# Layer norm's inverse standard deviation moved from the Scalar engine to the Vector engine in all four norms

A Trainium2 kernel in raw Bass, reviewed for correctness before it was run.

## The reference

~~~python
import numpy as np
import jax
import jax.numpy as jnp
def _softmax(x, axis=-1):
    return jax.nn.softmax(x, axis=axis)
def _gelu(x):
    return jax.nn.gelu(x, approximate=True)
def _silu(x):
    return jax.nn.silu(x)
def _sigmoid(x):
    return jax.nn.sigmoid(x)
def _layernorm(x, axis=-1, eps=1e-05):
    m = jnp.mean(x, axis=axis, keepdims=True)
    v = jnp.var(x, axis=axis, keepdims=True)
    return (x - m) / jnp.sqrt(v + eps)
def _scatter_add(tgt, idx, src, axis=0):
    return tgt.at[idx].add(src)
def _segment_sum(src, seg, n):
    return jax.ops.segment_sum(src, seg, n)
kernel_name = 'mk_gnn_resnorm_d4_gnn_r64_e3e996'
def setup_inputs(seed: int=0):
    np.random.seed(seed)
    _w = jnp.asarray
    def _rec_inputs():
        import jax
        import jax.numpy as jnp
        _gk = jax.random.key(seed)
        x = -0.0004402 + 1 * jax.random.normal(jax.random.fold_in(_gk, 1), (100000, 16), jnp.float32)
        src = jax.random.randint(jax.random.fold_in(_gk, 2), (50000,), 0, 100000, jnp.int32)
        dst = jnp.minimum((100000 * jax.random.uniform(jax.random.fold_in(_gk, 3), (50000,)) ** 2.0).astype(jnp.int32), 99999)
        _o = jnp.argsort(dst, stable=True)
        src = src[_o]
        dst = dst[_o]
        edge_attr_16 = -3.57403e-05 + 0.999761 * jax.random.normal(jax.random.fold_in(_gk, 12), (50000, 16), jnp.float32)
        edge_type_8 = jax.random.randint(jax.random.fold_in(_gk, 14), (50000,), 0, 8, jnp.int32)
        return (x, src, dst, edge_attr_16, edge_type_8)
    x, src, dst, edge_attr_16, edge_type_8 = _rec_inputs()
    def _L0_gnn_setup():
        import jax, jax.numpy as jnp
        import numpy as np
        N_NODES = 30000
        N_EDGES = 300000
        IN_FEATS = 16
        OUT_FEATS = 16
        EDGE_DIM = 16
        key = jax.random.key(seed)
        ks = jax.random.split(key, 8)
        feat = jax.random.normal(ks[0], (N_NODES, IN_FEATS), dtype=jnp.float32)
        efeat = jax.random.normal(ks[1], (N_EDGES, EDGE_DIM), dtype=jnp.float32)
        W_msg = jax.random.normal(ks[2], (EDGE_DIM, IN_FEATS * OUT_FEATS), dtype=jnp.float32) * 0.1
        b_msg = jnp.zeros((IN_FEATS * OUT_FEATS,), dtype=jnp.float32)
        W_attn = jax.random.normal(ks[3], (EDGE_DIM, IN_FEATS * OUT_FEATS), dtype=jnp.float32) * 0.1
        b_attn = jnp.zeros((IN_FEATS * OUT_FEATS,), dtype=jnp.float32)
        src = jax.random.randint(ks[4], (N_EDGES,), 0, N_NODES, dtype=jnp.int32)
        dst = jax.random.randint(ks[5], (N_EDGES,), 0, N_NODES, dtype=jnp.int32)
        return {'feat': feat, 'efeat': efeat, 'W_msg': W_msg, 'b_msg': b_msg, 'W_attn': W_attn, 'b_attn': b_attn, 'src': src, 'dst': dst}
    _L0_gnn_all = _L0_gnn_setup()
    _L0_gnn_in = {k: v for k, v in _L0_gnn_all.items() if k in ('W_msg', 'b_msg', 'W_attn', 'b_attn')}
    del _L0_gnn_all
    def _L1_gnn_setup():
        import jax, jax.numpy as jnp
        import numpy as np
        N_NODES = 50000
        N_EDGES = 12500
        D = 16
        key = jax.random.key(seed)
        k1, k2, k3, k4 = jax.random.split(key, 4)
        x = jax.random.normal(k1, (N_NODES, D), dtype=jnp.float32)
        edge_index = jax.random.randint(k2, (2, N_EDGES), 0, N_NODES, dtype=jnp.int64)
        W_tp = jax.random.normal(k3, (D, D, D), dtype=jnp.float32) * (1.0 / D)
        weight = jax.random.normal(k4, (D, D), dtype=jnp.float32) * 0.01
        bias = jnp.zeros((D,), dtype=jnp.float32)
        return {'x': x, 'edge_index': edge_index, 'W_tp': W_tp, 'weight': weight, 'bias': bias}
    _L1_gnn_all = _L1_gnn_setup()
    _L1_gnn_in = {k: v for k, v in _L1_gnn_all.items() if k in ('W_tp', 'weight', 'bias')}
    del _L1_gnn_all
    def _L2_gnn_setup():
        import jax, jax.numpy as jnp
        import numpy as np
        N_NODES = 3125
        N_EDGES = 50000
        F_IN = 16
        N_CLASSES = 16
        def _gin_conv(x, src, dst, eps, wa, ba, wb, bb, n_nodes):
            agg = jax.ops.segment_sum(x[src], dst, num_segments=n_nodes)
            h = (1.0 + eps) * x + agg
            h = jax.nn.relu(h @ wa + ba) @ wb + bb
            return h
        key = jax.random.key(seed)
        ks = jax.random.split(key, 8)
        s = 1.0 / np.sqrt(F_IN)
        return {'x': jax.random.normal(ks[0], (N_NODES, F_IN), dtype=jnp.float32), 'edge_index': jax.random.randint(ks[1], (2, N_EDGES), 0, N_NODES, dtype=jnp.int32), 'eps1': jnp.zeros((), dtype=jnp.float32), 'w1a': jax.random.normal(ks[2], (F_IN, 16), dtype=jnp.float32) * s, 'b1a': jnp.zeros((16,), dtype=jnp.float32), 'w1b': jax.random.normal(ks[3], (16, 16), dtype=jnp.float32) * 0.25, 'b1b': jnp.zeros((16,), dtype=jnp.float32), 'eps2': jnp.zeros((), dtype=jnp.float32), 'w2a': jax.random.normal(ks[4], (16, N_CLASSES), dtype=jnp.float32) * 0.25, 'b2a': jnp.zeros((N_CLASSES,), dtype=jnp.float32), 'w2b': jax.random.normal(ks[5], (N_CLASSES, N_CLASSES), dtype=jnp.float32) * 0.25, 'b2b': jnp.zeros((N_CLASSES,), dtype=jnp.float32)}
    _L2_gnn_all = _L2_gnn_setup()
    _L2_gnn_in = {k: v for k, v in _L2_gnn_all.items() if k in ('eps1', 'w1a', 'b1a', 'w1b', 'b1b', 'eps2', 'w2a', 'b2a', 'w2b', 'b2b')}
    del _L2_gnn_all
    def _L3_gnn_setup():
        import jax, jax.numpy as jnp
        import numpy as np
        N_NODES = 100000
        N_EDGES = 15625
        MSG_DIM = 16
        HID_DIM = 16
        N_EDGE_TYPE = 8
        key = jax.random.key(seed)
        ks = jax.random.split(key, 9)
        features = jax.random.normal(ks[0], (N_NODES, HID_DIM), dtype=jnp.float32)
        edge_src = jax.random.randint(ks[1], (N_EDGES,), 0, N_NODES, dtype=jnp.int32)
        edge_dst = jax.random.randint(ks[2], (N_EDGES,), 0, N_NODES, dtype=jnp.int32)
        edge_type = jax.random.randint(ks[3], (N_EDGES,), 0, N_EDGE_TYPE, dtype=jnp.int32)
        edge_emb = jax.random.normal(ks[4], (N_EDGE_TYPE, MSG_DIM * HID_DIM), dtype=jnp.float32) * 0.1
        s = 1.0 / np.sqrt(HID_DIM)
        w_ih = jax.random.uniform(ks[5], (3 * HID_DIM, MSG_DIM), minval=-s, maxval=s, dtype=jnp.float32)
        w_hh = jax.random.uniform(ks[6], (3 * HID_DIM, HID_DIM), minval=-s, maxval=s, dtype=jnp.float32)
        b_ih = jax.random.uniform(ks[7], (3 * HID_DIM,), minval=-s, maxval=s, dtype=jnp.float32)
        b_hh = jax.random.uniform(ks[8], (3 * HID_DIM,), minval=-s, maxval=s, dtype=jnp.float32)
        return {'features': features, 'edge_src': edge_src, 'edge_dst': edge_dst, 'edge_type': edge_type, 'edge_emb': edge_emb, 'w_ih': w_ih, 'w_hh': w_hh, 'b_ih': b_ih, 'b_hh': b_hh}
    _L3_gnn_all = _L3_gnn_setup()
    _L3_gnn_in = {k: v for k, v in _L3_gnn_all.items() if k in ('edge_emb', 'w_ih', 'w_hh', 'b_ih', 'b_hh')}
    del _L3_gnn_all
    return {'x': x, 'src': src, 'dst': dst, 'edge_attr_16': edge_attr_16, 'edge_type_8': edge_type_8, 'L0_gnn_W_msg': _L0_gnn_in['W_msg'], 'L0_gnn_b_msg': _L0_gnn_in['b_msg'], 'L0_gnn_W_attn': _L0_gnn_in['W_attn'], 'L0_gnn_b_attn': _L0_gnn_in['b_attn'], 'L1_gnn_W_tp': _L1_gnn_in['W_tp'], 'L1_gnn_weight': _L1_gnn_in['weight'], 'L1_gnn_bias': _L1_gnn_in['bias'], 'L2_gnn_eps1': _L2_gnn_in['eps1'], 'L2_gnn_w1a': _L2_gnn_in['w1a'], 'L2_gnn_b1a': _L2_gnn_in['b1a'], 'L2_gnn_w1b': _L2_gnn_in['w1b'], 'L2_gnn_b1b': _L2_gnn_in['b1b'], 'L2_gnn_eps2': _L2_gnn_in['eps2'], 'L2_gnn_w2a': _L2_gnn_in['w2a'], 'L2_gnn_b2a': _L2_gnn_in['b2a'], 'L2_gnn_w2b': _L2_gnn_in['w2b'], 'L2_gnn_b2b': _L2_gnn_in['b2b'], 'L3_gnn_edge_emb': _L3_gnn_in['edge_emb'], 'L3_gnn_w_ih': _L3_gnn_in['w_ih'], 'L3_gnn_w_hh': _L3_gnn_in['w_hh'], 'L3_gnn_b_ih': _L3_gnn_in['b_ih'], 'L3_gnn_b_hh': _L3_gnn_in['b_hh']}
def reference(x, src, dst, edge_attr_16, edge_type_8, L0_gnn_W_msg, L0_gnn_b_msg, L0_gnn_W_attn, L0_gnn_b_attn, L1_gnn_W_tp, L1_gnn_weight, L1_gnn_bias, L2_gnn_eps1, L2_gnn_w1a, L2_gnn_b1a, L2_gnn_w1b, L2_gnn_b1b, L2_gnn_eps2, L2_gnn_w2a, L2_gnn_b2a, L2_gnn_w2b, L2_gnn_b2b, L3_gnn_edge_emb, L3_gnn_w_ih, L3_gnn_w_hh, L3_gnn_b_ih, L3_gnn_b_hh):
    import jax
    import jax.numpy as jnp
    def _L0_gnn_ref(feat, efeat, W_msg, b_msg, W_attn, b_attn, src, dst):
        import jax, jax.numpy as jnp
        import numpy as np
        N_NODES = 30000
        N_EDGES = 300000
        IN_FEATS = 16
        OUT_FEATS = 16
        EDGE_DIM = 16
        N, in_f = feat.shape
        E = efeat.shape[0]
        w_m = (efeat @ W_msg + b_msg).reshape(E, in_f, -1)
        w_a = (efeat @ W_attn + b_attn).reshape(E, in_f, -1)
        h_src = feat[src][:, :, None]
        e1 = w_m * h_src
        e2 = w_a * h_src
        seg_max = jax.ops.segment_max(e2, dst, num_segments=N)
        ex = jnp.exp(e2 - seg_max[dst])
        denom = jax.ops.segment_sum(ex, dst, num_segments=N)
        attn = ex / denom[dst]
        ft = jax.ops.segment_sum(e1 * attn, dst, num_segments=N)
        return ft.sum(axis=1)
    def _L1_gnn_ref(x, edge_index, W_tp, weight, bias):
        import jax, jax.numpy as jnp
        import numpy as np
        N_NODES = 50000
        N_EDGES = 12500
        D = 16
        row, col = (edge_index[0], edge_index[1])
        xr = x[row]
        xc = x[col]
        messages = jnp.einsum('eu,ev,uvw->ew', xr, xc, W_tp)
        out = jnp.zeros((x.shape[0], D), dtype=x.dtype).at[row].add(messages)
        return out @ weight.T + bias
    def _L2_gnn_ref(x, edge_index, eps1, w1a, b1a, w1b, b1b, eps2, w2a, b2a, w2b, b2b):
        import jax, jax.numpy as jnp
        import numpy as np
        N_NODES = 3125
        N_EDGES = 50000
        F_IN = 16
        N_CLASSES = 16
        def _gin_conv(x, src, dst, eps, wa, ba, wb, bb, n_nodes):
            agg = jax.ops.segment_sum(x[src], dst, num_segments=n_nodes)
            h = (1.0 + eps) * x + agg
            h = jax.nn.relu(h @ wa + ba) @ wb + bb
            return h
        src, dst = (edge_index[0], edge_index[1])
        n = x.shape[0]
        h = jax.nn.relu(_gin_conv(x, src, dst, eps1, w1a, b1a, w1b, b1b, n))
        h = _gin_conv(h, src, dst, eps2, w2a, b2a, w2b, b2b, n)
        return jax.nn.log_softmax(h, axis=1)
    def _L3_gnn_ref(features, edge_src, edge_dst, edge_type, edge_emb, w_ih, w_hh, b_ih, b_hh):
        import jax, jax.numpy as jnp
        import numpy as np
        N_NODES = 100000
        N_EDGES = 15625
        MSG_DIM = 16
        HID_DIM = 16
        N_EDGE_TYPE = 8
        n_nodes = features.shape[0]
        A = edge_emb[edge_type].reshape(-1, MSG_DIM, HID_DIM)
        h_src = features[edge_src]
        msg = jnp.einsum('emh,eh->em', A, h_src)
        m = jax.ops.segment_sum(msg, edge_dst, num_segments=n_nodes)
        gi = m @ w_ih.T + b_ih
        gh = features @ w_hh.T + b_hh
        i_r, i_z, i_n = jnp.split(gi, 3, axis=-1)
        h_r, h_z, h_n = jnp.split(gh, 3, axis=-1)
        r = jax.nn.sigmoid(i_r + h_r)
        z = jax.nn.sigmoid(i_z + h_z)
        n = jnp.tanh(i_n + r * h_n)
        h_new = (1.0 - z) * n + z * features
        return h_new
    edge_index = jnp.stack([src, dst])
    x = _layernorm(x + _L0_gnn_ref(x, edge_attr_16, L0_gnn_W_msg, L0_gnn_b_msg, L0_gnn_W_attn, L0_gnn_b_attn, src, dst), axis=-1)
    x = _layernorm(x + _L1_gnn_ref(x, edge_index, L1_gnn_W_tp, L1_gnn_weight, L1_gnn_bias), axis=-1)
    x = _layernorm(x + _L2_gnn_ref(x, edge_index, L2_gnn_eps1, L2_gnn_w1a, L2_gnn_b1a, L2_gnn_w1b, L2_gnn_b1b, L2_gnn_eps2, L2_gnn_w2a, L2_gnn_b2a, L2_gnn_w2b, L2_gnn_b2b), axis=-1)
    x = _layernorm(x + _L3_gnn_ref(x, src, dst, edge_type_8, L3_gnn_edge_emb, L3_gnn_w_ih, L3_gnn_w_hh, L3_gnn_b_ih, L3_gnn_b_hh), axis=-1)
    return x
_drawn_inputs = setup_inputs
def setup_inputs(seed=0):
    import zlib
    import numpy as np
    out = dict(_drawn_inputs(seed))
    spreads = {'L0_gnn_b_msg': (0.0, 0.1),
     'L0_gnn_b_attn': (0.0, 0.547),
     'L1_gnn_bias': (0.0, 0.1),
     'L2_gnn_b1a': (0.0, 0.277),
     'L2_gnn_b1b': (0.0, 0.1),
     'L2_gnn_b2a': (0.0, 0.1),
     'L2_gnn_b2b': (0.0, 0.1)}
    factors = {}
    for name, (base, spread) in spreads.items():
        noise = np.random.default_rng([zlib.crc32(name.encode()), seed]).standard_normal(out[name].shape)
        drawn = base * np.exp(spread * noise) if base else spread * noise
        out[name] = jnp.asarray(drawn.astype(out[name].dtype))
    for name, factor in factors.items():
        out[name] = (out[name] * factor).astype(out[name].dtype)
    return out
~~~

## The kernel before

This version passed the check below.

Parts that the change does not touch are left out, as marked.

~~~python
from contextlib import ExitStack
import concourse.bass as bass
from concourse import mybir
FP32 = mybir.dt.float32
BF16 = mybir.dt.bfloat16
I32 = mybir.dt.int32
FP16 = mybir.dt.float16
ALU = mybir.AluOpType
ACT = mybir.ActivationFunctionType
AX = mybir.AxisListType.X
P = 128
F = 16
N_NODES = 100000
N_EDGES = 50000
TYPES = 8
SLOTS = 56
NODE_TILE = P * SLOTS
NODE_TILES = -(-N_NODES // NODE_TILE)
NP = NODE_TILES * NODE_TILE
PACK = P // F
PACKS = SLOTS // PACK
W = SLOTS * F
ET = 512
TILES = -(-N_EDGES // ET)
EP = TILES * ET
SUB = ET // P
CH = 2
PARTS = 3
GJ = 7
G = GJ * P
GROUPS = EP // G
COLS = EP // P
BLOCK = P * PACK
BLOCKS = NP // BLOCK
SG = 8
SLOT_GROUPS = -(-(COLS + BLOCKS - 1) // (2 * SG)) * 2
TILE_GROUPS = COLS // SG
QUEUE = 4
SQ = -(-SLOT_GROUPS * SG // P)
SN = SQ * P
DST_PASSES = 3
LOOP_FROM, LOOP_TO, DEPTH = 6, TILES - 4, 5
CLEARS = (LOOP_TO - LOOP_FROM) // 2
CLEAR_SLOTS = -(-(NP + G) // (CLEARS * P))
TABLES = 3
AHEAD = 13
EXPAND_TO = SLOT_GROUPS - AHEAD - 1
CLEAR_ROWS = CLEAR_SLOTS * P
EPS = 1e-5
FAR = -1e30
C_ID, C_TRI, C_BLK, C_TRASH, C_IOTA, C_SELO = 0, 128, 128 + G, 136 + G, 136 + G + GJ, 144 + G + GJ
C_N = C_SELO + F
# ... lines 53 to 55 left out
A_N = 324
def build_program(nc, x, ef, wlog, repcon, src_t, dst_t, next_t, src_row, dst_row, prev_row, type_row, first_row,
# ... lines 58 to 60 left out
    with ctx:
        def sb(name, shape, dt=FP32):
            return ctx.enter_context(nc.sbuf_tensor(name, shape, dt))
        def sem(name):
            return ctx.enter_context(nc.semaphore(name))
        def pair(name):
            return [sem(name + "0"), sem(name + "1")]
        def dram(name, shape, dt=FP32):
            return nc.dram_tensor(name, shape, dt).ap()
# ... lines 70 to 84 left out
        UNIT, N_UNITS, N_ACC = 1024, 20, -(-(BLOCKS + 1) * P // 1024)
# ... lines 86 to 130 left out
        LONG = CH * (ET + 1)
# ... lines 132 to 152 left out
        vv = sb("vv", [P, W])
        xm = sb("xm", [P, W])
        st = sb("st", [P, 6, SLOTS])
        wbk = [sb(f"wb{k}", [P, 4 * F * F]) for k in range(2)]
        bd = [sb(f"bd{k}", [P, P]) for k in range(4)]
# ... lines 158 to 183 left out
        ps = [ctx.enter_context(nc.psum_tensor(f"ps{k}", [P, 1024], FP32)) for k in range(4)]
        ysl = [ps[3][:, 512 * b:512 * b + P] for b in range(2)]
        msg, io_p = ps[1][:, 0:P], ps[1][:, 512:512 + P]
        block = ctx.enter_context(nc.Block())
        cst_in, keys_in, zero_made, first_made = (sem(n) for n in ("cst_in", "keys_in", "zero_made", "first_made"))
        ft_zero, sums_zero = sem("ft_zero"), sem("sums_zero")
        k_same, k_far, k_m, k_idx = (sem(n) for n in ("k_same", "k_far", "k_m", "k_idx"))
        tables_out, next_in = sem("tables_out"), sem("next_in")
        w_tp, w_made, w_bias = sem("w_tp"), sem("w_made"), sem("w_bias")
        main_in, fidx_in = pair("main_in"), pair("fidx_in")
        xidx_in, x_gathered = sem("xidx_in"), sem("x_gathered")
        xT_ps, xT_sb, h_ps, h_sb, wa_ps, wm_ps = (sem(n) for n in ("xT_ps", "xT_sb", "h_ps", "h_sb", "wa_ps", "wm_ps"))
        e2_done, m_first, m_done, e1_done, w_done, r_done, p_first, q_first = (
            sem(n) for n in ("e2_done", "m_first", "m_done", "e1_done", "w_done", "r_done", "p_first", "q_first"))
        p_done, c_done, q_done, den_done, num_done, ln_done, inv_done, rat_done = (
            sem(n) for n in ("p_done", "c_done", "q_done", "den_done", "num_done", "ln_done", "inv_done", "rat_done"))
        split_done, casts = sem("split_done"), sem("casts")
        ft_ps, ft_sb = sem("ft_ps"), sem("ft_sb")
        ft_scattered = pair("ft_scattered")
        sum_in, rel_in, added = pair("sum_in"), pair("rel_in"), [sem(f"added{k}") for k in range(TABLES)]
        y_zero, blk_done, turned_done, expand_ps, masked_done, red_done, y_done_all = (
            sem(n) for n in ("y_zero", "blk_done", "turned_done", "expand_ps", "masked_done", "red_done", "y_done_all"))
        first_in, row_made, counted, v_shift, v_ones, v_n, v_t, v_b, v_idx = (
            sem(n) for n in ("first_in", "row_made", "counted", "v_shift", "v_ones", "v_n", "v_t", "v_b", "v_idx"))
        v_rows, v_rel, v_cast, v_turned, v_off, slots_done, offs_in, src_in, type_in = (
            sem(n) for n in ("v_rows", "v_rel", "v_cast", "v_turned", "v_off", "slots_done", "offs_in",
                             "src_in", "type_in"))
        d_gathered = [sem(f"d_gathered{q}") for q in range(QUEUE)]
        picked, tiles_ready, io_done, mask_done, y_copied = (
            sem(n) for n in ("picked", "tiles_ready", "io_done", "mask_done", "y_copied"))
        oneh_done, placed_done, slot_ps, acc_done = (
            sem(n) for n in ("oneh_done", "placed_done", "slot_ps", "acc_done"))
        kcf_done, eq_done, kdf_done, kmd_done, sidx_done, comb_ps, comb_sb = (
            sem(n) for n in ("kcf_done", "eq_done", "kdf_done", "kmd_done", "sidx_done", "comb_ps", "comb_sb"))
        tmask_done, zt_done, ztT_ps, ztT_sb, ym_ps, msg_done = (
            sem(n) for n in ("tmask_done", "zt_done", "ztT_ps", "ztT_sb", "ym_ps", "msg_done"))
        ACC_ZEROS = 1
        TYPES_DONE = TILE_GROUPS + TILE_GROUPS % 2
        def slot_sums(k, n):
            if k < DST_PASSES - 1:
                return ps[0] if n % 2 else ps[2]
            return ps[0] if n > TYPES_DONE and n % 2 else ps[2]
        node_in, late_in, stored = pair("node_in"), pair("late_in"), pair("stored")
        v_done, s_own, s_xm, s_sq, s_ve, s_sd, y_done = (
            sem(n) for n in ("v_done", "s_own", "s_xm", "s_sq", "s_ve", "s_sd", "y_done"))
        b_tps, b_tsb, b_ps, b_pool, b_z, b_zb = (
            sem(n) for n in ("b_tps", "b_tsb", "b_ps", "b_pool", "b_z", "b_zb"))
        b_read = [sem(f"b_read{k}") for k in range(4)]
        g_y, g_tps, g_tsb, g_hps, g_hsb, g_ops, g_o = (
            sem(n) for n in ("g_y", "g_tps", "g_tsb", "g_hps", "g_hsb", "g_ops", "g_o"))
        l_max, l_zc, l_ex, l_se, l_ln, l_t = (sem(n) for n in ("l_max", "l_zc", "l_ex", "l_se", "l_ln", "l_t"))
        u_tps, u_tsb, u_ps, u_g, u_sig, u_rh, u_in, u_n, u_zx, u_zd = (
            sem(n) for n in ("u_tps", "u_tsb", "u_ps", "u_g", "u_sig", "u_rh", "u_in", "u_n", "u_zx", "u_zd"))
        def static(i):
            return isinstance(i, int)
        def inside(i, c, n):
            return not static(i) or 0 <= 2 * i + c < n
        def later(i, c, least=0):
            return not static(i) or 2 * i + c >= least
        def landed(k, i, c):
            even = len(range(k, GJ, TABLES))
            both_groups = even + len(range((k - 1) % TABLES, GJ, TABLES))
            return (i + c // 2) * both_groups + c % 2 * even
        def table_of(n, j):
            return (j + n % 2) % TABLES
        def expand_steps(eng, step):
            steps(eng, step, 0, 2, EXPAND_TO // 2 * 2, GROUPS)
        def nth(i, c):
            return i + c // 2
        def steps(eng, step, first, loop_from, loop_to, last):
            for t in range(first, loop_from):
                step(0, t)
            with eng.Fori(loop_from // 2, loop_to // 2) as i:
                step(i, 0)
                step(i, 1)
            for t in range(loop_to, last):
                step(0, t)
        NODE_HALF = NODE_TILES // 2
        def node_steps(eng, step, peeled=1):
            step(0, 0)
            step(0, 1)
            with eng.Fori(1, NODE_HALF - peeled) as i:
                step(i, 0)
                step(i, 1)
            for k in range(NODE_HALF - peeled, NODE_HALF):
                step(k, 0)
# ... lines 270 to 290 left out
        def multiply(eng, o, products, x_tile, g, k):
            s0 = g * PACK + 2 * k
            return eng.tensor_tensor(o.rearrange("p (s w u) -> p s w u", s=2, u=F),
                                     products.rearrange("p (s w u) -> p s w u", s=2, u=F),
                                     x_tile.rearrange("p (k f) -> p k f", f=F)[:, s0:s0 + 2, :].unsqueeze(2)
                                     .broadcast_to((P, 2, F, F)), ALU.mult)
        NODE_PHASES = 5
        node_loads = [[(xin, x), (ain, ft_t)], [(xin, sums[0]), (ain, sums[1]), (rin, sums[2])], [(xin, x2_t)],
# ... lines 299 to 313 left out
        def _(sp):
# ... lines 315 to 380 left out
            def node_stage(ph):
# ... lines 382 to 394 left out
                def step(i, c):
                    d = (c + 1) % 2
                    i1 = i + (c + 1) // 2
                    if ph >= 2 and inside(i, c + 3, NODE_TILES):
                        free(i1, d)
                        load(i1 + 1, d)
                    wait(y_done, node_count(ph, i, c) + 1)
                    if ph:
                        sp.dma_start(rows(node_store[ph], i, c), tiled(yout[c][:, :])).then_inc(stored[c], 16)
# ... lines 404 to 540 left out
        def _(act):
# ... lines 542 to 557 left out
                if inside(i, c - 4, TILES):
                    act.wait_ge(ft_ps, 2 * i + c - 4 + 1)
                    if later(i, c - 4, 2):
                        act.wait_ge(ft_scattered[b], 16 * SUB * nth(i, c - 4))
                    act.activation(fts[b][:, :], ps[3][:, 512:512 + SUB * F], ACT.Copy).then_inc(ft_sb, 1)
                if inside(i, c - 2, TILES):
                    act.wait_ge(den_done, 2 * i + c - 2 + 1)
                    if later(i, c - 2, 1):
                        act.wait_ge(inv_done, 2 * i + c - 2)
                    act.activation(lnd[:, :, :], body(den[b]), ACT.Ln).then_inc(ln_done, 1)
                    act.wait_ge(ln_done, 2 * i + c - 2 + 1)
                    if later(i, c - 2, 1):
                        act.wait_ge(rat_done, 2 * i + c - 2)
                    act.activation(inv[:, :, :], lnd[:, :, :], ACT.Exp, scale=-1.0).then_inc(inv_done, 1)
                copy_xT(i, c + 1)
                if inside(i, c, TILES):
                    act.wait_ge(w_done, n + 1)
                    if later(i, c, 2):
                        act.wait_ge(num_done, n - 1)
                    act.activation(body(uu[b]), ww[:, :, :], ACT.Relu, scale=-1.0).then_inc(r_done, 1)
                    act.activation(body(dd[b]), ww[:, :, :], ACT.Relu).then_inc(r_done, 1)
                    act.wait_ge(r_done, 2 * n + 1)
                    act.activation(body(uu[b]), body(uu[b]), ACT.Exp, scale=-1.0).then_inc(p_done, 1)
                    act.wait_ge(r_done, 2 * n + 2)
                    act.activation(body(dd[b]), body(dd[b]), ACT.Exp, scale=-1.0).then_inc(c_done, 1)
            def copy_xT(i, c):
                if not inside(i, c, TILES):
                    return
                act.wait_ge(xT_ps, 2 * i + c + 1)
                if later(i, c, 1):
                    act.wait_ge(h_ps, 2 * i + c)
                act.activation(xT[:, :], ps[3][0:PARTS * F, 0:ET], ACT.Copy).then_inc(xT_sb, 1)
            act.preload_act_table_set("natural_log_exp_and_others")
            copy_xT(0, 0)
            softmax_steps(act, step)
            def norm(ph, i, c, between=None):
                n = node_count(ph, i, c)
                act.wait_ge(s_xm, n + 1)
                act.activation(sq[:, :], xm[:, :], ACT.Square).then_inc(s_sq, 1)
                if between:
                    between()
                act.wait_ge(s_ve, n + 1)
                act.activation(st[:, 3, :], st[:, 2, :], ACT.Sqrt).then_inc(s_sd, 1)
            def both(eng, body):
                with eng.Fori(0, NODE_HALF) as i:
                    body(i, 0)
                    body(i, 1)
            def sum_by_source():
                def copy_blocks(i, c):
                    if not inside(i, c, SLOT_GROUPS):
                        return
                    b = c % 2
                    _, at = nc.values_load_multi_w_load_instructions(
                        offs[0:1, bass.ds((2 * i + c) * SG, SG)], engines=[mybir.EngineType.Activation], min_val=0,
                        max_val=BLOCKS * P,
                        skip_runtime_bounds_check_because="the offsets are clipped where they are made")
                    if later(i, c, 2):
                        act.wait_ge(expand_ps, 2 * i + c - 1)
                    for j in range(SG):
                        last = act.activation(xblk[b][:, j * P:(j + 1) * P].rearrange("p (f q) -> p q f", f=F),
                                              x1s[:, bass.ds(at[j], P)].rearrange("p (q f) -> p q f", f=F), ACT.Copy)
                    last.then_inc(blk_done, 1)
                def step(i, c):
                    b = c % 2
                    n = 2 * i + c
                    copy_blocks(i, c + AHEAD + 2)
                    act.wait_ge(comb_ps, n + 1)
                    if later(i, c, 2):
                        for k in range(TABLES):
                            act.wait_ge(added[k], 16 * landed(k, i, c - 1))
                    act.activation(cmb[b][:, :, :].rearrange("p a b -> p (a b)"),
                                   ps[3][:, 512 * b:512 * b + GJ * F], ACT.Copy).then_inc(comb_sb, 1)
                act.wait_ge(y_done, NODE_TILES)
                act.wait_ge(y_zero, 2)
                for n in range(AHEAD + 2):
                    copy_blocks(0, n)
                expand_steps(act, step)
            def sum_by_destination(k):
                base = SLOT_GROUPS * k
                typed = k == DST_PASSES - 1
                need = act.alloc_register(f"need{k}")
                if k:
                    act.wait_ge(g_hsb, NODE_TILES * k)
                act.activation(io_p, io_8[:, :], ACT.Copy).then_inc(io_done, 1)
                act.wait_ge(y_done, node_count(k + 2, 0, 0))
                for t in range(NODE_TILES):
                    act.activation(acc[:, t * W:(t + 1) * W], zero[:, :], ACT.Copy)
# ... lines 645 to 661 left out
                def pick(i, c):
                    b = c % 2
                    n = 2 * i + c
                    _, at = nc.values_load_multi_w_load_instructions(
                        picks[0:1, bass.ds(n, 1), :].rearrange("a g j -> a (g j)"),
                        engines=[mybir.EngineType.Activation], min_val=0, max_val=(COLS - 1) * F,
                        skip_runtime_bounds_check_because="the tiles are clipped where they are made")
                    if typed:
                        act.wait_ge(msg_done, min(n + 1, TILE_GROUPS))
# ... lines 671 to 741 left out
            def gin_out(i, c):
# ... lines 743 to 746 left out
                act.wait_ge(l_se, n + 1)
                act.activation(st[:, 5, :], st[:, 4, :], ACT.Ln).then_inc(l_ln, 1)
                gin_hidden(1, i, c + 1)
                norm(3 - 1, i, c)
# ... lines 751 to 776 left out
        def _(pe):
# ... lines 778 to 792 left out
            def step(i, c):
# ... lines 794 to 804 left out
                if inside(i, c, TILES):
# ... lines 806 to 812 left out
                    pe.wait_ge(main_in[b], 32 * (nth(i, c) + 1))
                    for k, used, made in ((0, w_done, wa_ps), (1, e1_done, wm_ps)):
                        if later(i, c, 1):
                            pe.wait_ge(used, n)
                        elif k == 0:
                            pe.wait_ge(w_made, TYPES)
                        for h in range(CH):
                            last = pe.matmul(ps[k][:, h * ET:(h + 1) * ET],
                                             wl[:, (k * CH + h) * P:(k * CH + h + 1) * P], eft[b][:, :],
                                             start=True, stop=True)
                        last.then_inc(made, 1)
                transpose(i, c + 1)
            def transpose(i, c):
# ... lines 826 to 869 left out
            def sum_by_destination(k):
# ... lines 871 to 881 left out
                def messages(g):
# ... lines 883 to 890 left out
                    last.then_inc(ym_ps, 1)
                def slots(i, c):
                    b = c % 2
                    n = c
# ... lines 895 to 907 left out
                if typed:
# ... lines 909 to 911 left out
                    for n in range(SLOT_GROUPS):
                        turn(n + 2)
                        messages(n + 1)
                        slots(0, n)
                else:
                    steps(pe, slots, 0, 2, SLOT_GROUPS, SLOT_GROUPS)
            sum_by_source()
            def turn(i, c, g):
# ... lines 920 to 989 left out
        def _(dve):
# ... lines 991 to 1000 left out
            dve.wait_ge(k_same, 1)
            dve.tensor_scalar(kt, kd, -1.0, -FAR, ALU.add, ALU.mult).then_inc(k_far, 1)
            dve.wait_ge(next_in, 32)
            dve.wait_ge(counted, 3)
            dve.tensor_tensor(kd, ka, kb, ALU.is_equal).then_inc(k_same, 1)
            dve.tensor_tensor(kt2, kspare, ka, ALU.subtract).then_inc(k_same, 1)
            dve.wait_ge(k_same, 3)
            dve.tensor_tensor(kt2, kt2, kd, ALU.mult).then_inc(k_m, 1)
            dve.wait_ge(k_m, 1)
            dve.tensor_tensor(ko, kt2, ka, ALU.add).then_inc(k_idx, 1)
# ... lines 1011 to 1018 left out
            for q in range(SQ):
                dve.scalar_tensor_tensor(kjunk[q], vsum, sl_s[:, q:q + 1], ones, ALU.is_le, ALU.mult,
                                         accum_out=sl_n[:, q:q + 1]).then_inc(v_n, 1)
            dve.wait_ge(v_n, SQ)
# ... lines 1023 to 1026 left out
            dve.wait_ge(v_b, 1)
            dve.tensor_scalar(sl_base[:, :], sl_b[:, :], float(BLOCKS), float(BLOCK), ALU.min, ALU.mult).then_inc(v_b, 1)
            dve.tensor_scalar(sl_tab[:, 0:SQ], sl_b[:, :], float(BLOCKS), float(P), ALU.min, ALU.mult).then_inc(v_off, 1)
            dve.tensor_scalar(sl_tab[:, SQ:2 * SQ], sl_t[:, :], float(F), None, ALU.mult).then_inc(v_off, 1)
            dve.wait_ge(v_idx, 1)
            dve.tensor_scalar(sl_gi[:, :], sl_ti[:, :], SG.bit_length() - 1, None,
# ... lines 1033 to 1050 left out
            dve.wait_ge(v_cast, 3)
            dve.tensor_scalar(rel_b, relp_s, 1.0 / PACK, None, ALU.mult).then_inc(v_cast, 1)
            dve.wait_ge(v_turned, 2)
            dve.tensor_copy(relp[:, :], ps[1][:, 0:SN]).then_inc(slots_done, 1)
# ... lines 1055 to 1066 left out
            for k, a in enumerate((A_W1A, A_W1B, A_W2A, A_W2B)):
                dve.tensor_tensor(bd[k][:, :].rearrange("p (j f) -> p j f", f=F),
                                  prm[:, a:a + F].unsqueeze(1).broadcast_to((P, PACK, F)), bmask,
                                  ALU.mult).then_inc(w_bias, 1)
            for k, a, cols in ((0, A_WIH, (0, 1, 2, None)), (1, A_WHH, (0, 1, None, 2))):
                for q, g in enumerate(cols):
# ... lines 1073 to 1075 left out
                    else:
                        dve.tensor_tensor(o.rearrange("p (j f) -> p j f", f=F),
                                          prm[:, a + g * F:a + (g + 1) * F].unsqueeze(1).broadcast_to((P, PACK, F)),
                                          bmask, ALU.mult).then_inc(w_bias, 1)
            WEIGHTS_MADE = 16
            flatg = bgate[:, :, :].rearrange("p a b -> p (a b)")
# ... lines 1082 to 1088 left out
            for j in range(PACK):
                o = wbk[j // 4][:, (j % 4) * 256:(j % 4 + 1) * 256]
                dve.tensor_scalar(o.rearrange("p (w u) -> p w u", u=F),
                                  ps[0][:, 0:256].rearrange("p (u w) -> p w u", u=F), blk[:, j:j + 1], None,
                                  ALU.mult).then_inc(w_made, 1)
            dve.wait_ge(w_bias, WEIGHTS_MADE)
            dve.wait_ge(tables_out, 80)
# ... lines 1096 to 1112 left out
            def step(i, c):
# ... lines 1114 to 1118 left out
                if inside(i, c, TILES):
                    dve.wait_ge(h_sb, n + 1)
                    dve.wait_ge(wa_ps, n + 1)
                    dve.tensor_tensor(ps[0][:, :], ps[0][:, :], flat(hS), ALU.mult).then_inc(e2_done, 1)
                    dve.wait_ge(main_in[b], 32 * (nth(i, c) + 1))
                    if later(i, c, 1):
# ... lines 1125 to 1134 left out
                    dve.wait_ge(wm_ps, n + 1)
                    dve.tensor_tensor(flat(e1[b]), ps[1][:, :], flat(hS), ALU.mult).then_inc(e1_done, 1)
                if inside(i, c - 1, TILES):
                    m = n - 1
                    o = 1 - b
                    dve.wait_ge(p_done, m + 1)
                    if later(i, c - 1, 1):
                        dve.wait_ge(num_done, m)
                    dve.scalar_tensor_tensor(body(qq), body(uu[o]), 1.0, e1[o], ALU.mult, ALU.mult).then_inc(q_done, 1)
                    dve.wait_ge(c_done, m + 1)
                    if later(i, c - 1, 1):
                        dve.wait_ge(p_first, m)
                    dve.tensor_tensor_scan(den[o], dd[o], uu[o], 0.0, ALU.mult, ALU.add).then_inc(den_done, 1)
                    dve.wait_ge(q_done, m + 1)
                    if later(i, c - 1, 1):
                        dve.wait_ge(q_first, m)
                    dve.tensor_tensor_scan(num[o], dd[o], qq, 0.0, ALU.mult, ALU.add).then_inc(num_done, 1)
                if inside(i, c - 2, TILES):
                    m = n - 2
                    dve.wait_ge(inv_done, m + 1)
                    if later(i, c - 2, 2):
                        dve.wait_ge(ft_ps, m - 1)
                    dve.wait_ge(num_done, m + 1)
                    dve.scalar_tensor_tensor(rat[b], body(num[b]), 1.0, inv, ALU.mult, ALU.mult).then_inc(rat_done, 1)
            split(0, 0)
            softmax_steps(dve, step)
            def both(body):
                with dve.Fori(0, NODE_HALF) as i:
                    body(i, 0)
                    body(i, 1)
            slots = lambda t: t.rearrange("p (k f) -> p k f", f=F)
            over = lambda t: t.unsqueeze(2).broadcast_to((P, SLOTS, F))
            def wait_yout(ph, i, c):
                if ph > 1 or later(i, c, 2):
                    dve.wait_ge(stored[c], i * 16 + 16 * NODE_HALF * (ph - 1))
            def norm(ph, n_norm, i, c, v, between=()):
                n = NODE_TILES * n_norm + 2 * i + c
                dve.wait_ge(v_done, n + 1)
                dve.tensor_reduce(st[:, 0, :], slots(v), AX, ALU.add).then_inc(s_own, 1)
                dve.wait_ge(s_own, 3 * n + 1)
                dve.scalar_tensor_tensor(slots(xm[:, :]), over(st[:, 0, :]), -1.0 / F, slots(v),
                                         ALU.mult, ALU.add).then_inc(s_xm, 1)
                if between:
                    between[0]()
                dve.wait_ge(s_sq, n + 1)
                dve.tensor_reduce(st[:, 1, :], slots(sq[:, :]), AX, ALU.add).then_inc(s_own, 1)
                dve.wait_ge(s_own, 3 * n + 2)
                dve.tensor_scalar(st[:, 2, :], st[:, 1, :], 1.0 / F, EPS, ALU.mult, ALU.add).then_inc(s_ve, 1)
                if between:
                    between[1]()
                dve.wait_ge(s_sd, n + 1)
                dve.reciprocal(st[:, 3, :], st[:, 3, :]).then_inc(s_own, 1)
                dve.wait_ge(s_own, 3 * n + 3)
                if ph:
                    wait_yout(ph, i, c)
                made = yout[c][:, :] if ph else x1s[:, bass.ds((2 * i + c) * W, W)]
                dve.tensor_tensor(slots(made), slots(xm[:, :]), over(st[:, 3, :]),
                                  ALU.mult).then_inc(y_done, 1)
            def sum_by_source():
                tri = cst[:, C_TRI + G - P:C_TRI + G]
                def turned_one_hot(i, c):
                    if not inside(i, c, SLOT_GROUPS):
                        return
                    b = c % 2
                    dve.wait_ge(rel_in[b], 16 * (nth(i, c) + 1))
                    if later(i, c, 2):
                        dve.wait_ge(expand_ps, 2 * i + c - 1)
                    dve.tensor_scalar(turned_oneh[b], rel_row[b], sl_s[:, 0:1], None,
                                      ALU.is_equal).then_inc(turned_done, 1)
                def expand(i, c):
                    if not inside(i, c, SLOT_GROUPS):
                        return
                    turned_one_hot(i, c + 1)
                    b = c % 2
                    n = 2 * i + c
                    dve.wait_ge(expand_ps, n + 1)
                    if later(i, c, 1):
                        dve.wait_ge(red_done, n)
                    dve.tensor_tensor(
                        masked.rearrange("p (s f j) -> p s f j", s=SG, f=F),
                        ps[b][:, :].rearrange("p (s f j) -> p s f j", s=SG, f=F),
                        jmask[:, bass.ds(n * SG * PACK, SG * PACK)].rearrange("p (s j) -> p s j", s=SG)
                        .unsqueeze(2).broadcast_to((P, SG, F, PACK)), ALU.mult).then_inc(masked_done, 1)
                    dve.wait_ge(masked_done, n + 1)
                    if later(i, c, 1):
                        dve.wait_ge(y_done_all, SG * n)
                    dve.tensor_reduce(red.rearrange("p (s f) -> p s f", s=SG),
                                      masked.rearrange("p (s f j) -> p s f j", s=SG, f=F), AX, ALU.add
                                      ).then_inc(red_done, 1)
                    _, at = nc.values_load_multi_w_load_instructions(
                        picks[0:1, bass.ds(n, 1), 0:SG].rearrange("a g j -> a (g j)"),
                        engines=[mybir.EngineType.DVE], min_val=0, max_val=(COLS - 1) * F,
                        skip_runtime_bounds_check_because="the tiles are clipped where they are made")
                    dve.wait_ge(red_done, n + 1)
                    for j in range(SG):
                        if j or later(i, c, 1):
                            dve.wait_ge(y_done_all, SG * n + j)
                        o = y_sum[:, bass.ds(at[j], F)]
                        dve.tensor_tensor(o, o, red[:, j * F:(j + 1) * F], ALU.add).then_inc(y_done_all, 1)
                def keys(i, c):
# ... lines 1235 to 1243 left out
                    for j in range(GJ):
                        last = dve.scalar_tensor_tensor(eqm[b][:, j * P:(j + 1) * P], krow[b][:, j * P:(j + 1) * P],
                                                        kcf[b][:, j:j + 1], tri, ALU.is_equal, ALU.mult,
                                                        accum_out=cnt[b][:, j:j + 1])
                    last.then_inc(eq_done, 1)
# ... lines 1249 to 1252 left out
                    dve.scalar_tensor_tensor(kmd[:, :], cnt[b][:, :], 1.5, kdf[:, :], ALU.is_gt,
                                             ALU.mult).then_inc(kmd_done, 1)
                    dve.wait_ge(kmd_done, n + 1)
                    if later(i, c, 2):
# ... lines 1257 to 1269 left out
            def sum_by_destination(k):
# ... lines 1271 to 1275 left out
                def place_types(g):
# ... lines 1277 to 1286 left out
                    dve.tensor_tensor(zt[b].rearrange("p (t k f) -> p t k f", t=SG, f=F),
                                      tmask[b][:, :, :].unsqueeze(3).broadcast_to((P, SG, TYPES, F)),
                                      dy[:, g * SG:(g + 1) * SG, :].unsqueeze(2).broadcast_to((P, SG, TYPES, F)),
                                      ALU.mult).then_inc(zt_done, 1)
                def one_hot(i, c):
                    if not inside(i, c, SLOT_GROUPS):
# ... lines 1293 to 1298 left out
                def place(i, c):
# ... lines 1300 to 1303 left out
                    dve.tensor_tensor(
# ... lines 1305 to 1307 left out
                        ysl[b].rearrange("p (s f) -> p s f", s=SG).unsqueeze(2).broadcast_to((P, SG, PACK, F)),
                        ALU.mult).then_inc(placed_done, 1)
                def collect(i, c):
                    _, at = nc.values_load_multi_w_load_instructions(
                        offs[0:1, bass.ds((2 * i + c) * SG, SG)], engines=[mybir.EngineType.DVE], min_val=0,
                        max_val=BLOCKS * P,
                        skip_runtime_bounds_check_because="the offsets are clipped where they are made")
                    for j in range(SG):
                        if j % (SG // 2) == 0:
# ... lines 1317 to 1337 left out
            def first(i, c):
                wait_loaded(dve, 0, i, c)
                dve.tensor_tensor(vv[:, :], xin[c][:, :], ain[c][:, :], ALU.add).then_inc(v_done, 1)
                norm(0, 0, i, c, vv[:, :])
            dve.wait_ge(slots_done, 3)
# ... lines 1343 to 1357 left out
            def bilinear_pack(i, c, g):
# ... lines 1359 to 1362 left out
                for k in range(PACK // 2):
# ... lines 1364 to 1367 left out
                    s0 = g * PACK + 2 * k
                    dve.tensor_reduce(slots(zz)[:, s0:s0 + 2, :],
                                      ([prod[n_par(c, g)]] + pool_prod)[k].rearrange("p (s w u) -> p s w u", s=2, u=F),
                                      AX, ALU.add).then_inc(b_z, 1)
            def bilinear(i, c):
# ... lines 1373 to 1375 left out
                dve.wait_ge(b_z, 4 * PACKS * (m + 1))
                dve.tensor_tensor(slots(zz), slots(zz),
                                  prm[:, A_BTP:A_BTP + F].unsqueeze(1).broadcast_to((P, SLOTS, F)),
                                  ALU.add).then_inc(b_zb, 1)
                dve.wait_ge(b_zb, m + 1)
                dve.tensor_tensor(vv[:, :], zz, x1_of(i, c), ALU.add).then_inc(v_done, 1)
                norm(1, 1, i, c, vv[:, :], [lambda g=g: bilinear_pack(i, c + 1, g) for g in range(2)])
            first_pair(0, 0, 0)
# ... lines 1384 to 1387 left out
            def gin_ahead(q, ph, i, c):
# ... lines 1389 to 1394 left out
                dve.scalar_tensor_tensor(yy, xin[c % 2][:, :], prm[:, A_EPS1 + q:A_EPS1 + q + 1], acc_of(i, c),
                                         ALU.mult, ALU.add).then_inc(g_y, 1)
            def gin(q, ph, i, c, dst):
                n = NODE_TILES * q + 2 * i + c
                dve.wait_ge(g_ops, n + 1)
                dve.wait_ge(y_done, node_count(ph, i, c))
                a = A_B1B + F * q
                dve.tensor_tensor(slots(dst), slots(ps[2][:, 0:W]),
                                  prm[:, a:a + F].unsqueeze(1).broadcast_to((P, SLOTS, F)),
                                  ALU.add).then_inc(g_o, 1)
                dve.wait_ge(g_o, n + 1)
            def gin_first(i, c):
                gin_ahead(0, 2, i, c + 1)
                gin(0, 2, i, c, zz)
                wait_yout(2, i, c)
                dve.tensor_scalar(yout[c][:, :], zz, 0.0, None, ALU.max).then_inc(y_done, 1)
            wait_sums(dve, 0)
            gin_ahead(0, 2, 0, 0)
            node_steps(dve, gin_first)
            sum_by_destination(1)
            def gin_second(i, c):
                gin(1, 3, i, c, zz)
                n = 2 * i + c
                dve.tensor_reduce(st[:, 4, :], slots(zz), AX, ALU.max).then_inc(l_max, 1)
                dve.wait_ge(l_max, n + 1)
                dve.tensor_tensor(slots(zc), slots(zz), over(st[:, 4, :]), ALU.subtract).then_inc(l_zc, 1)
                gin_ahead(1, 3, i, c + 1)
                dve.wait_ge(l_ex, n + 1)
                dve.tensor_reduce(st[:, 4, :], slots(ex), AX, ALU.add).then_inc(l_se, 1)
                dve.wait_ge(l_zc, n + 1)
                wait_late(dve, 3, i, c)
                dve.tensor_tensor(vv[:, :], zc, ain[c][:, :], ALU.add).then_inc(l_t, 1)
                dve.wait_ge(l_ln, n + 1)
                dve.wait_ge(l_t, n + 1)
                dve.tensor_tensor(slots(vv[:, :]), slots(vv[:, :]), over(st[:, 5, :]),
                                  ALU.subtract).then_inc(v_done, 1)
                norm(3, 2, i, c, vv[:, :])
            wait_sums(dve, 1)
# ... lines 1433 to 1435 left out
            def gru(i, c):
# ... lines 1437 to 1439 left out
                dve.wait_ge(u_g, PACKS * (n + 1))
                dve.tensor_tensor(rh, gates[c][0], gates[c][3], ALU.mult).then_inc(u_rh, 1)
                dve.wait_ge(u_rh, n + 1)
                dve.tensor_tensor(gates[c][2], rh, gates[c][2], ALU.add).then_inc(u_in, 1)
# ... lines 1444 to 1447 left out
                dve.wait_ge(u_zx, n + 1)
                dve.tensor_tensor(rh, zx, gates[c][1], ALU.mult).then_inc(u_zd, 1)
                dve.tensor_tensor(vv[:, :], nn, xin[c][:, :], ALU.add).then_inc(l_t, 1)
                dve.wait_ge(u_zd, n + 1)
                dve.wait_ge(l_t, NODE_TILES + n + 1)
                dve.tensor_tensor(vv[:, :], vv[:, :], rh, ALU.add).then_inc(v_done, 1)
                norm(4, 3, i, c, vv[:, :])
            def gates_ahead(i, c, packs):
# ... lines 1456 to 1469 left out
def kernel(**inputs):
# ... lines 1471 to 1478 left out
    tiled = lambda w: np.tile(w, (PACK, 1))
    on_all = lambda v: np.tile(v.reshape(1, -1), (P, 1))
# ... lines 1481 to 1490 left out
    block_node = np.tile((PACK * p[None, :] + np.arange(PACK, dtype=np.float32)[:, None]).reshape(1, -1), (P, 1))
# ... lines 1492 to 1494 left out
    par = np.concatenate([
        on_all(a["L1_gnn_bias"]), on_all(a["L2_gnn_b1b"]), on_all(a["L2_gnn_b2b"]),
        on_all(a["L3_gnn_b_ih"]), on_all(a["L3_gnn_b_hh"]),
        np.tile(a["L2_gnn_b1a"], PACK)[:, None], np.tile(a["L2_gnn_b2a"], PACK)[:, None],
# ... lines 1499 to 1503 left out
    wtp = np.tile(a["L1_gnn_W_tp"].transpose(2, 0, 1)[:, :, None, :], (1, 1, PACK, 1)).reshape(F, F * P)
    par16 = np.concatenate([a["L1_gnn_weight"].T, wtp], axis=1)
    arrays = {
# ... lines 1507 to 1510 left out
        "repcon": np.tile(rep.reshape(F, CH * P), (PARTS, 1)),
# ... lines 1512 to 1519 left out
    args = [nc.dram_tensor(f"in_{k}", v.shape, mybir.dt.from_np(v.dtype), kind="ExternalInput").ap()
            for k, v in arrays.items()]
    out = nc.dram_tensor("out_x", (NP, F), FP32, kind="ExternalOutput").ap()
# ... lines 1523 to 1526 left out
~~~

## The change

Each of the four layer norms used to send its variance to the Scalar engine for a square root and take the result back for a reciprocal. The change computes the per-node scale in one Vector instruction from the sum of squares, and folds the remaining constant `F ** 0.5` into the final multiply. This removes two semaphores, a round trip between engines, one Vector instruction per norm and the use of the Sqrt table next to Ln and Exp.

~~~diff
--- before.py
+++ after.py
@@ -223,10 +223,9 @@
             if k < DST_PASSES - 1:
                 return ps[0] if n % 2 else ps[2]
             return ps[0] if n > TYPES_DONE and n % 2 else ps[2]
         node_in, late_in, stored = pair("node_in"), pair("late_in"), pair("stored")
-        v_done, s_own, s_xm, s_sq, s_ve, s_sd, y_done = (
-            sem(n) for n in ("v_done", "s_own", "s_xm", "s_sq", "s_ve", "s_sd", "y_done"))
+        v_done, s_own, s_xm, s_sq, y_done = (sem(n) for n in ("v_done", "s_own", "s_xm", "s_sq", "y_done"))
         b_tps, b_tsb, b_ps, b_pool, b_z, b_zb = (
             sem(n) for n in ("b_tps", "b_tsb", "b_ps", "b_pool", "b_z", "b_zb"))
         b_read = [sem(f"b_read{k}") for k in range(4)]
         g_y, g_tps, g_tsb, g_hps, g_hsb, g_ops, g_o = (
@@ -595,10 +594,8 @@
                 act.wait_ge(s_xm, n + 1)
                 act.activation(sq[:, :], xm[:, :], ACT.Square).then_inc(s_sq, 1)
                 if between:
                     between()
-                act.wait_ge(s_ve, n + 1)
-                act.activation(st[:, 3, :], st[:, 2, :], ACT.Sqrt).then_inc(s_sd, 1)
             def both(eng, body):
                 with eng.Fori(0, NODE_HALF) as i:
                     body(i, 0)
                     body(i, 1)
@@ -1178,19 +1175,17 @@
                     between[0]()
                 dve.wait_ge(s_sq, n + 1)
                 dve.tensor_reduce(st[:, 1, :], slots(sq[:, :]), AX, ALU.add).then_inc(s_own, 1)
                 dve.wait_ge(s_own, 3 * n + 2)
-                dve.tensor_scalar(st[:, 2, :], st[:, 1, :], 1.0 / F, EPS, ALU.mult, ALU.add).then_inc(s_ve, 1)
+                dve.tensor_scalar(st[:, 3, :], st[:, 1, :], F * EPS, -0.5, ALU.add, ALU.mult).then_inc(s_own, 1)
                 if between:
                     between[1]()
-                dve.wait_ge(s_sd, n + 1)
-                dve.reciprocal(st[:, 3, :], st[:, 3, :]).then_inc(s_own, 1)
                 dve.wait_ge(s_own, 3 * n + 3)
                 if ph:
                     wait_yout(ph, i, c)
                 made = yout[c][:, :] if ph else x1s[:, bass.ds((2 * i + c) * W, W)]
-                dve.tensor_tensor(slots(made), slots(xm[:, :]), over(st[:, 3, :]),
-                                  ALU.mult).then_inc(y_done, 1)
+                dve.scalar_tensor_tensor(slots(made), slots(xm[:, :]), F ** 0.5, over(st[:, 3, :]),
+                                         ALU.mult, ALU.mult).then_inc(y_done, 1)
             def sum_by_source():
                 tri = cst[:, C_TRI + G - P:C_TRI + G]
                 def turned_one_hot(i, c):
                     if not inside(i, c, SLOT_GROUPS):
~~~

## The check

The check is the build for the chip, then a run in the instruction-level simulator with its race detector on. The run must end, and the outputs must be finite and agree with the reference within bounds. The ways it can end:

A. it passes
B. a data race: two accesses to the same memory (SBUF, PSUM or DRAM) that nothing orders, a PSUM bank conflict among them
C. a semaphore race: a wait that different increments can meet, or an increment or clear that is not ordered with a wait and can change what the wait sees
D. deadlock or hang: instructions wait on each other for ever, whether the build finds the cycle, the simulator stops, or the run times out
E. NaN or inf turns up in an output or on the way
F. wrong values: finite, but they differ from the reference by more than the check allows
G. a read of memory that was never written or still holds another tile's data, or an access out of bounds
H. the build refuses the kernel: no space, an operand or instruction that the hardware rules do not allow, or a check of the builder such as low-precision accumulation
I. the chip stops the program with an error

## The review, before the run

**Numerics of the new scale (least trusted place).** The old code computed `1/sqrt(ss/F + EPS)`, with ss the sum of squares in `st[:, 1, :]`. An equivalent form is `F**0.5 * (ss + F*EPS)**-0.5`, and the constants `F * EPS`, `-0.5` and `F ** 0.5` fit that form exactly.

The instruction is `dve.tensor_scalar(st[:, 3, :], st[:, 1, :], F * EPS, -0.5, ALU.add, ALU.mult)`. Its second operation is a multiply, so it yields `-0.5*(ss + 1.6e-4)`. No power is taken anywhere. The final instruction then writes `xm * 4 * (-0.5) * ss`, which is `-2*ss*xm`. With ss near 16·v², each norm acts as about -32·v³ instead of v/|v|.

**Does it stay finite?** Rough sizes, layer by layer:
- Norm 0: v is about 1 for nodes without incoming edges, so the output is about 30. It is about 1.9 for nodes with edges, so the output is about 200.
- Norm 1: a node without messages has v near 30, and its output is about 1e6. A bilinear message is about |xr||xc|/16, or 6e3 to 4e4. After the 0.01 weights v is in the hundreds to thousands, and outputs reach 1e11. The tail goes well beyond that.
- Norm 2, after the two GIN layers: log-softmax keeps the magnitude of its input. A value of 1e6 becomes about 3e19, and 1e12 becomes about 3e37. Anything much above 2e12 passes the fp32 limit of 3.4e38 and becomes inf.
- Norm 3, after the GRU: squaring a typical 3e19 gives 9e38, which is inf in `sq`. The sum and the scale are then inf, and the product is inf, or NaN where xm is 0. The one-hot and block-diagonal matmuls also multiply inf by 0 and spread NaN to neighbouring nodes.

The kernel should therefore give non-finite values, not merely wrong ones. The Vector engine computes in fp32 (the Trainium skill, "VectorE: DVE Perf Modes"), so no wider range is available inside it.

**Semaphore counts.** `s_own` still gets three increments per norm: the mean reduce, the square reduce and now the `tensor_scalar` in place of the reciprocal. The waits `3 * n + 1`, `3 * n + 2` and `3 * n + 3` match on every trip. `s_ve` and `s_sd` lose their increments and waits on both engines together. No visible line still names them, so no wait is left without a producer.

**`st[:, 3, :]`.** The Vector engine is now its only visible writer and reader. The read follows the `3 * n + 3` wait. The next norm's overwrite stands behind its own `3 * n + 2` wait, whose increment is on a Vector instruction issued after the previous read; `xm` is likewise overwritten only behind the `3 * n + 1` wait.

**`sq` and `xm`.** The Scalar engine still writes `sq` after `s_xm`, and the Vector engine reads it after `s_sq`. The next Square waits for the next `s_xm`. That increment comes after the previous reduce of `sq` has completed through `3 * n + 2`, and after the last read of `xm` in queue order. Safe.

**Orderings lost with `s_ve` and `s_sd`.** `y_done` used to imply through `s_sd` that the Scalar engine had finished `between()`; the remaining `s_sq` wait reaches only to Square. The visible bilinear work has its own `b_*` semaphores, and `gin_out` calls `norm(3 - 1, i, c)` with nothing between. Some of the `between` work is out of view, so a small race risk remains.

**`yout` reuse.** `wait_yout` still precedes the final write, and `y_done` is still raised by the instruction that writes it. Safe.

**Shapes and build rules.** `over(st[:, 3, :])` is [P, SLOTS, F], like the other two operands. Everything touched is fp32 in SBUF, with immediate scalars and no PSUM bank. A broadcast operand already appears in the `xm` instruction. No new space is allocated.

**Uninitialised reads.** `st[:, 2, :]` is no longer written, and no visible line reads it.

Chances: A 1%, B 3%, C 1%, D 1%, E 82%, F 10%, G 1%, H 1%, I 0%.

Forecast: E

## The result

The version produced NaN or inf.

~~~text
NonfiniteError: yout0 has 6198 nonfinite elements, 5.404227120535714%
~~~

## Why

**The fault.** The changed scale line is

`dve.tensor_scalar(st[:, 3, :], st[:, 1, :], F * EPS, -0.5, ALU.add, ALU.mult).then_inc(s_own, 1)`

With ss the sum of squares in `st[:, 1, :]`, a norm needs `F**0.5 * (ss + F*EPS)**-0.5`. The constants 1.6e-4, -0.5 and 4 are those of that form, but the second operation is a multiply. The line therefore stores `-0.5*(ss + 1.6e-4)`. The final `scalar_tensor_tensor` multiplies by `F ** 0.5`, so a norm writes about `-2*ss*xm` where it should write `xm/sqrt(ss/16 + EPS)`.

**How inf comes about.** A value of magnitude v leaves as roughly 32·v³, and four norms in a row compound this. By estimate, the first norm writes tens to hundreds, with larger tails. The second writes from about 1e6 to 1e11 and beyond. In the third, any v above about 2.2e12 passes 3.4e38, since 32·v³ then exceeds it.

**What the message adds.** 6198 elements at 5.404227120535714% means 114688 elements, which is 128 × 896, or P × W. The tool thus names one whole tile, `yout[0]`.

Norms with `ph` of 1 or more write that tile, and so does `gin_first`. The first norm writes `x1s`, so it is not the place.

Also, 6198 is 387 × 16 + 6, so the bad elements do not make up whole nodes. An infinite scale would spoil all 16 features of a node, as inf or, where `xm` is 0, NaN. So, if a norm wrote these values, in at least one node the scale was finite and only some products overflowed. That is overflow in the last multiply, not only in `sq`. The `max` in `gin_first` also writes this tile, but by the estimate its values lie far below the limit.

Together with the size estimate, this fits best the norm after the second GIN layer, on a tile with c = 0. The tool does not name the phase, the trip or the instruction, so this placing is an inference.

**Repair (no repair is shown).** The smallest change in meaning is to make the second operation a power, so that `-0.5` is an exponent: `(ss + F*EPS)` to the power -0.5. The rest of the change already fits that: the constant `F ** 0.5`, and three `s_own` increments against waits up to `3 * n + 3`. Not run. Whether this builder and the Vector engine offer such an operation is not shown.

The repair with the best support is to restore the earlier lines: `tensor_scalar` into `st[:, 2, :]`, the Scalar engine's Sqrt, the reciprocal, the plain final multiply, and `s_ve` and `s_sd`. That is the version that passed. Either repair, the first only if it can be built, is aimed at the scale itself and does not merely hide the non-finite values.

**What has nothing to do with it.** The semaphore removal does not produce the overflow. `s_ve` and `s_sd` lose their increments and waits together, and `s_own` keeps three increments per norm. Clamping or masking the output would only remove the non-finite report and leave the values wrong.

**What is not settled.** The run reported the non-finite tile and nothing else. It does not show whether the rest of the change would be free of races once the arithmetic is right, nor how accurate it would be.

## On a chip

Yes: the instructions would compute the same cubic growth on a chip, so the result would be wrong and would overflow. This rests on the code's arithmetic and on the Trainium skill, page "VectorE: DVE Perf Modes", which gives the engine's compute as fp32; no chip run is shown.

## The review in hindsight

The review was right. The step that decided it was reading the operations beside the constants: "Its second operation is a multiply, so it yields `-0.5*(ss + 1.6e-4)`". It then carried the sizes through all four norms, which is what separated non-finite values from merely wrong ones.

Its weak point, if the placing above is right, was where it put the weight. It gave the sure overflow to the last norm ("squaring a typical 3e19 gives 9e38, which is inf in `sq`") and treated the norm before it as a matter of tails. The tool names `yout0` with a count that is not a multiple of 16, which points to products overflowing one by one in a final multiply. The review's own threshold for the third norm, "Anything much above 2e12", fits that better. The spread of NaN through the matmuls, which it also offered, is not shown by the run.

## What to carry to other kernels

When several instructions are fused into one with two operations, write out the formula with the operation names put in, and try it on one value. Here ss = 16 should give a scale near 1 after the factor of 4, and the code gives about -32.

Constants that match the intended formula say nothing about the operation that joins them. When a normalization is replaced by something that grows, follow the magnitude through every later layer: here the growth compounded from norm to norm until it passed the fp32 limit.
